# A change to a kernel

A Trainium2 kernel in raw Bass. Each change is traced through the code before it is run; then its result is given, and at the end why.

## The inputs

From the reference program:

~~~python
kernel_name = 'mk_macaron_d2_jaxref_r8_6c8524'
~~~

The reference program's inputs, by name, type and shape:

~~~text
L0_attn_x: float32 [2, 512, 512]
L0_attn_w_attn: float32 [1536, 512]
L0_attn_w_proj: float32 [512, 512]
L0_attn_adapter_wte: float32 [10, 512]
L0_attn_gating: float32 [1]
L0_ffn_W: float32 [512, 512]
L0_ffn_b: float32 [512]
L0_ffn_A: float32 [512, 32]
L0_ffn_Bmat: float32 [32, 512]
L0_ffn_LiMEs: float32 [8, 32]
L1_attn_wq: float32 [4096, 512]
L1_attn_wk: float32 [1024, 512]
L1_attn_wv: float32 [1024, 512]
L1_attn_wo: float32 [512, 4096]
L1_ffn_gate_w: float32 [16, 512]
L1_ffn_w_gate_up: float32 [16, 256, 512]
L1_ffn_w_down: float32 [16, 512, 128]
L1_ffn_shared_w_gate_up: float32 [1024, 512]
L1_ffn_shared_w_down: float32 [512, 512]
~~~

## The kernel

This version passes the check below. Parts that the changes do not touch are left out, as marked.

~~~python
from contextlib import ExitStack
import numpy as np
import concourse.bass as bass
from concourse import mybir
F32 = mybir.dt.float32
F32R = mybir.dt.float32r
BF16 = mybir.dt.bfloat16
U32 = mybir.dt.uint32
ALU = mybir.AluOpType
ACT = mybir.ActivationFunctionType
AX = mybir.AxisListType.X
RMAX = bass.bass_isa.ReduceOp.max
P = 128
B, T, C = 2, 512, 512
NT = B * T // P
TB = T // P
KC = C // P
# ... lines 18 to 21 left out
E0, RANK = 8, 32
NW0 = C + RANK + E0
HALF0 = NW0 // 2
H1, KV1, D1 = 32, 8, 128
G1 = H1 // KV1
E1, MI, SI = 16, 128, 512
# ... lines 28 to 34 stand in the diff
    order += [(None, n) for n in range(TILES)] + [(2, 0), (2, 1)]
    return order + [(3, 0), (3, 1)]
TRI = TB * (TB + 1) // 2
class Stage:
    used = []
    def __init__(self, nc, ctx, name):
# ... lines 41 to 46 left out
    def sb(self, name, shape, dt=F32):
        return self.ctx.enter_context(self.nc.sbuf_tensor(f"{self.name}_{name}", shape, dt))
    def ps(self, name, shape, dt=F32):
        return self.ctx.enter_context(self.nc.psum_tensor(f"{self.name}_{name}", shape, dt))
    def sem(self, name):
        Stage.used.append(self.nc.alloc_semaphore(f"{self.name}_{name}"))
        return Stage.used[-1]
def wait(eng, sem, count):
    if not (isinstance(count, int) and count <= 0):
        eng.wait_ge(sem, count)
# ... lines 57 to 61 left out
def three_passes(pe, out, w_hi, w_lo, m_hi, m_lo, first, last):
    pe.matmul(out, w_hi, m_hi, start=first, stop=False)
    pe.matmul(out, w_hi, m_lo, start=False, stop=False)
    return pe.matmul(out, w_lo, m_hi, start=False, stop=last)
def spread(ap, shape):
    return ap.unsqueeze(len(shape) - 1).broadcast_to(shape)
def load_stage(nc, env, dram):
    with ExitStack() as ctx:
        s = Stage(nc, ctx, "load")
        loaded = s.sem("loaded")
        with nc.Block() as block:
            @block.sync
            def _(sp):
                sp.dma_start(env["ident"][:, :], dram["ident"]).then_inc(loaded, 16)
                sp.dma_start(env["x"][:, :, :], dram["x"].rearrange("(t p) c -> p t c", p=P)).then_inc(loaded, 16)
                sp.wait_ge(loaded, 32)
def layernorm_stage(nc, env, name):
    x, xhi, xlo, ident = env["x"], env["xhi"], env["xlo"], env["ident"]
    with ExitStack() as ctx:
# ... lines 81 to 90 left out
        with nc.Block() as block:
            @block.vector
            def _(dve):
# ... lines 94 to 99 left out
                dve.tensor_scalar(ve[:, :], mv[:, :, 1], 1e-5, None, ALU.add).then_inc(var_ready, 1)
# ... lines 101 to 107 left out
                dve.tensor_scalar(rb[:, :], rc[:, :], -0.5, 1.5, ALU.mult, ALU.add).then_inc(rstd_step, 1)
# ... lines 109 to 111 left out
                for t in range(NT):
                    dve.tensor_scalar(xn[:, t, :], x[:, t, :], mv[:, t, 0:1], rc[:, t:t + 1],
                                      ALU.subtract, ALU.mult).then_inc(xn_ready, 1)
                for n, (h, k) in enumerate(banks):
                    dve.wait_ge(hi_ready, n + 1)
                    dve.tensor_tensor(xlo[:, k, h * T:(h + 1) * T], turned[n][:, :], xhi[:, k, h * T:(h + 1) * T],
                                      ALU.subtract).then_inc(lo_ready, 1)
# ... lines 119 to 133 left out
def lime_ffn_stage(nc, env, dram, name):
    x, xhi, xlo, ident = env["x"], env["xhi"], env["xlo"], env["ident"]
    with ExitStack() as ctx:
        s = Stage(nc, ctx, name)
        w, whi, wlo = s.sb("w", [P, KC, NW0]), s.sb("whi", [P, KC, NW0], F32R), s.sb("wlo", [P, KC, NW0], F32R)
# ... lines 139 to 151 left out
        w_loaded, c_loaded = s.sem("w_loaded"), s.sem("c_loaded")
        al_ready, al_copied, whi_ready, wlo_ready = (s.sem(n) for n in ("al_ready", "al_copied", "whi_ready", "wlo_ready"))
# ... lines 154 to 160 left out
        with nc.Block() as block:
# ... lines 162 to 170 left out
            def _(pe):
# ... lines 172 to 178 left out
                for t in range(NT):
                    if t >= 4:
                        pe.wait_ge(h_taken, t - 3)
                    for half in range(2):
                        out = bank[2 * (t % 4) + half][:, 0:HALF0]
                        cols = slice(half * HALF0, (half + 1) * HALF0)
                        for k in range(KC):
                            tok = slice(t * P, (t + 1) * P)
# ... lines 187 to 223 left out
            def _(dve):
                step = [0]
                def routed(ins):
                    step[0] += 1
                    ins.then_inc(route, 1)
                    dve.wait_ge(route, step[0])
# ... lines 230 to 275 left out
                dve.tensor_tensor(lh[:, :, :], pr[:, :, :], spread(top[:, :, 1], [P, NT, E0]), ALU.subtract).then_inc(gap_ready, 1)
# ... lines 277 to 294 left out
                for t in range(NT):
                    dve.wait_ge(delta_ready, t + 1)
                    dve.tensor_tensor(x[:, t, :], bank[4 + t % 4][:, :], x[:, t, :], ALU.add).then_inc(x_added, 1)
class Norm:
    def __init__(self, s, env, banks):
        self.x, self.xhi, self.xlo, self.ident, self.bank = env["x"], env["xhi"], env["xlo"], env["ident"], banks
# ... lines 301 to 307 left out
        self.order = [(h, k) for h in range(B) for k in range(KC)]
    def vector_rows(self, dve):
# ... lines 310 to 316 left out
        dve.tensor_scalar(ve[:, :], mv[:, :, 1], 1e-5, None, ALU.add).then_inc(self.var_ready, 1)
# ... lines 318 to 324 left out
        dve.tensor_scalar(rb[:, :], rc[:, :], -0.5, 1.5, ALU.mult, ALU.add).then_inc(self.rstd_step, 1)
# ... lines 326 to 328 left out
        for t in range(NT):
            dve.tensor_scalar(self.xn[:, t, :], x[:, t, :], mv[:, t, 0:1], rc[:, t:t + 1], ALU.subtract, ALU.mult).then_inc(self.xn_ready, 1)
    def vector_lo(self, dve):
        for n, (h, k) in enumerate(self.order):
            dve.wait_ge(self.hi_ready, n + 1)
            cols = slice(h * T, (h + 1) * T)
            dve.tensor_tensor(self.xlo[:, k, cols], self.bank[n][:, :], self.xhi[:, k, cols], ALU.subtract).then_inc(self.lo_ready, 1)
    def scalar(self, act):
        act.wait_ge(self.var_ready, 1)
        act.activation(self.sd[:, :], self.ve[:, :], ACT.Sqrt).then_inc(self.std_ready, 1)
        for n, (h, k) in enumerate(self.order):
            act.wait_ge(self.turned_ready, n + 1)
            act.activation(self.xhi[:, k, h * T:(h + 1) * T], self.bank[n][:, :], ACT.Copy).then_inc(self.hi_ready, 1)
# ... lines 342 to 347 left out
def moe_stage(nc, env, dram, name):
    x, xhi, xlo, ident = env["x"], env["xhi"], env["xlo"], env["ident"]
    xd, ys = env["xd"], env["ys"]
    NC = KC * 2 * MI + C
    GU = 2 * MI
    items = moe_items()
    weight_of, users = [], []
    for u, n in items:
        key = ("tile", n) if u is None else ("unit", u)
        if key not in users:
            users.append(key)
        weight_of.append(users.index(key))
    NI, NW = len(items), len(users)
# ... lines 361 to 373 stand in the diff
        ghi, glo = s.sb("ghi", [P, KC, P], F32R), s.sb("glo", [P, KC, P], F32R)
        expert, before = s.sb("expert", [P, E1]), s.sb("before", [P, P])
        tri, ones = s.sb("tri", [P, P], BF16), s.sb("ones", [P, P], BF16)
        lgt = s.sb("lgt", [E1, NT * P])
        lg, ex, pr = s.sb("lg", [P, NT, E1]), s.sb("ex", [P, NT, E1]), s.sb("pr", [P, NT, E1])
        mx, sm, rs = s.sb("mx", [P, NT]), s.sb("sm", [P, NT]), s.sb("rs", [P, NT])
        top, at, atf = s.sb("top", [P, NT, 8]), s.sb("at", [P, NT, 8], U32), s.sb("atf", [P, NT, 8])
        wtop = s.sb("wtop", [P, NT, 2])
        pick = [s.sb(f"pick{n}", [P, NT, E1]) for n in range(2)]
        both = s.sb("both", [P, NT, E1], BF16)
        e128, over, ends, jump = (s.sb(n, [P, E1]) for n in ("e128", "over", "ends", "jump"))
        beyond, closed, spare = s.sb("beyond", [P, E1, TB * B - 1]), s.sb("closed", [P, OVER, E1]), s.sb("spare", [P, OVER])
        place, placed = s.sb("place", [P, NT, E1]), s.sb("placed", [P, NT, E1])
        slotf, slot, owner = s.sb("slotf", [P, 2 * NT]), s.sb("slot", [P, 2 * NT], U32), s.sb("owner", [P, OVER], U32)
        lane, ids = s.sb("lane", [P, P]), s.sb("ids", [P, 2 * NT + 1])
        across, within = s.sb("across", [P, 2 * NT], U32), s.sb("within", [P, 2 * NT], U32)
        acrossf, withinf = s.sb("acrossf", [P, 2 * NT]), s.sb("withinf", [P, 2 * NT])
        lanes, tiles = s.sb("lanes", [P, 2 * NT, P], BF16), s.sb("tiles", [P, 2 * NT, TILES])
# ... lines 392 to 406 stand in the diff
        c_loaded, g_loaded, zeroed, ghi_ready, glo_ready, masks = (s.sem(n) for n in ("c_loaded", "g_loaded", "zeroed", "ghi_ready", "glo_ready", "masks"))
        lt_ready, lt_copied, lp_ready = s.sem("lt_ready"), s.sem("lt_copied"), s.sem("lp_ready")
# ... lines 409 to 420 stand in the diff
        inverse = bank[2]
        down, xt = bank[0:2], bank[2:4]
        left, right = (bank[4], bank[6]), (bank[5], bank[7])
        def part(w, k, which):
            return w[:, k * GU + which * MI:k * GU + (which + 1) * MI]
        def dn(w):
# ... lines 427 to 432 stand in the diff
        def taken(eng, groups):
            if groups > 0:
                wait(eng, y_copied, sum(kinds[:groups]))
                wait(eng, step_added, groups - sum(kinds[:groups]))
        with nc.Block() as block:
# ... lines 438 to 458 stand in the diff
                wait(sp, zeroed, 1)
# ... lines 460 to 530 stand in the diff
                for half in range(2):
                    wait(pe, norm.lo_ready, KC * (half + 1))
                    tok = slice(half * T, (half + 1) * T)
                    for k in range(KC):
                        last = three_passes(pe, lt[half][:, :], ghi[:, k, :], glo[:, k, :], xhi[:, k, tok], xlo[:, k, tok], k == 0, k == KC - 1)
                    last.then_inc(lt_ready, 1)
                wait(pe, lt_copied, 2)
                for t in range(NT):
                    last = pe.transpose(lp[:, t, :], lgt[:, t * P:(t + 1) * P], ident[0:E1, 0:E1])
# ... lines 540 to 560 left out
                for n in range(2 * NT):
                    last = pe.matmul(inverse[:, 0:2 * TILES], lanes[:, n, :], sources[:, n, :, :].rearrange("p a n -> p (a n)"), start=n == 0, stop=n == 2 * NT - 1)
                last.then_inc(inverse_ready, 1)
                step_up(3)
                step_down(2)
                wait(pe, source_ready, 1)
                turn_tokens(0)
                for i in range(LEAD, NI):
# ... lines 569 to 583 stand in the diff
                    else:
                        step_gate(i)
                        step_up(i)
                        step_down(i - 1)
# ... lines 588 to 621 stand in the diff
                split_hi(0)
                split_hi(1)
                wait(act, logit_ready, 1)
                act.activation(ex[:, :, :], lg[:, :, :], ACT.Exp).then_inc(exp_ready, 1)
# ... lines 626 to 673 stand in the diff
                    t, c = divmod(n, 2)
                    wait(pool, combined, n - YG + 1)
                    pool.indirect_dma_start(yg[n % YG], None, ys[:, :], bass.IndirectOffsetOnAxis(ap=slot[:, c * NT + t:c * NT + t + 1], axis=0)).then_inc(gathered[n % YG], 16)
            @block.vector
            def _(dve):
                step = [0]
                written = {}
                joined = [0]
                done = [0] * NI
                def routed(ins):
# ... lines 684 to 695 stand in the diff
                    dve.scalar_tensor_tensor(out=x[:, tile, :], in0=src, scalar=scalar, in1=x[:, tile, :], op0=ALU.mult, op1=ALU.add).then_inc(sem, 1)
                    written[tile] = (sem, count)
# ... lines 698 to 726 stand in the diff
                    wait(dve, y_stored[n % 3], 16 * (n // 3))
                    if n == 0:
                        wait(dve, xn_stored, 16)
                        wait(dve, norm.turned_ready, B * KC)
                    dve.tensor_copy(yb[n % 3], down[d % 2][:, :]).then_inc(y_copied, 1)
                def combine(count):
                    for _ in range(count):
                        n = joined[0]
                        if n < 2 * NT:
                            t, c = divmod(n, 2)
                            wait(dve, gathered[n % YG], 16 * (n // YG + 1))
                            add(t, yg[n % YG], wtop[:, t, c:c + 1], combined, n + 1)
                            joined[0] += 1
                norm.vector_rows(dve)
                wait(dve, ghi_ready, 1)
                dve.tensor_tensor(glo[:, :, :], gw[:, :, :], ghi[:, :, :], ALU.subtract).then_inc(glo_ready, 1)
                norm.vector_lo(dve)
                wait(dve, c_loaded, 16 * 4)
                dve.tensor_scalar(e128[:, :], expert[:, :], float(P), None, ALU.mult).then_inc(route, 1)
                step[0] += 1
                split_lo(0)
                for half in range(2):
                    dve.wait_ge(lt_ready, half + 1)
                    dve.tensor_copy(lgt[:, half * T:(half + 1) * T], lt[half][0:E1, :]).then_inc(lt_copied, 1)
                dve.wait_ge(lp_ready, 1)
                routed(dve.tensor_reduce(mx[:, :], lp, AX, ALU.max))
                dve.tensor_tensor(lg[:, :, :], lp, spread(mx[:, :], [P, NT, E1]), ALU.subtract).then_inc(logit_ready, 1)
# ... lines 754 to 767 left out
                index = expert[:, :].unsqueeze(1).broadcast_to([P, NT, E1])
                for n in range(2):
                    dve.tensor_tensor(pick[n][:, :, :], index, spread(atf[:, :, n], [P, NT, E1]), ALU.is_equal).then_inc(route, 1)
                step[0] += 2
                dve.wait_ge(route, step[0])
                dve.tensor_tensor(both[:, :, :], pick[0][:, :, :], pick[1][:, :, :], ALU.add).then_inc(both_ready, 1)
# ... lines 774 to 809 left out
                dve.tensor_tensor(tiles[:, :, :], lane[:, 0:TILES].unsqueeze(1).broadcast_to([P, 2 * NT, TILES]),
                                  spread(acrossf[:, :], [P, 2 * NT, TILES]), ALU.is_equal).then_inc(route, 1)
                step[0] += 1
                dve.tensor_tensor(lanes[:, :, :], lane[:, :].unsqueeze(1).broadcast_to([P, 2 * NT, P]),
                                  spread(withinf[:, :], [P, 2 * NT, P]), ALU.is_equal).then_inc(sources_ready, 1)
                dve.wait_ge(route, step[0])
                dve.tensor_tensor(sources[:, :, 0, :], tiles[:, :, :], spread(ids[:, 0:2 * NT], [P, 2 * NT, TILES]), ALU.mult).then_inc(sources_ready, 1)
                dve.tensor_scalar(sources[:, :, 1, :], tiles[:, :, :], ids[:, 2 * NT:2 * NT + 1], None, ALU.mult).then_inc(sources_ready, 1)
                product(2)
                add_step(1, 2)
# ... lines 820 to 863 stand in the diff
def gqa_stage(nc, env, dram, name):
    x, xhi, xlo, ident = env["x"], env["xhi"], env["xlo"], env["ident"]
    SCALE = float(D1) ** -0.5
    NU = B * G1
    with ExitStack() as ctx:
        s = Stage(nc, ctx, name)
        parts = {"kv": KC * 2 * D1, "q": G1 * KC * D1, "o": G1 * C}
        pieces = {"kv": 1, "q": G1, "o": G1}
        raw = {k: s.sb(f"{k}raw", [P, n]) for k, n in parts.items()}
        whi = {k: s.sb(f"{k}whi", [P, n], F32R) for k, n in parts.items()}
        wlo = {k: s.sb(f"{k}wlo", [P, n], F32R) for k, n in parts.items()}
        khi, klo = s.sb("khi", [P, B * T], F32R), s.sb("klo", [P, B * T], F32R)
# ... lines 876 to 888 left out
        whi_ready = {k: s.sem(f"{k}whi_ready") for k in parts}
# ... lines 890 to 901 left out
        def col(a, n, w=P):
# ... lines 903 to 914 left out
        with nc.Block() as block:
            @block.sync
            def _(sp):
                for k in ("kv", "q", "o"):
                    sp.dma_start(raw[k][:, :], dram["gqa_" + k][0]).then_inc(loaded[k], 16)
                with sp.Fori(0, LAST) as g:
                    for k in ("kv", "q", "o"):
                        wait(sp, wlo_ready[k], pieces[k] * (g + 1))
                        sp.dma_start(raw[k][:, :], dram["gqa_" + k][bass.ds(g + 1, 1), :, :].rearrange("a p n -> p (a n)")).then_inc(loaded[k], 16)
            @block.tensor
            def _(pe):
# ... lines 926 to 980 left out
                def out_projection(g, u):
# ... lines 982 to 984 left out
                    tok = slice(t * P, (t + 1) * P)
# ... lines 986 to 1054 left out
            def _(act):
                def split_hi(k, n, piece=0):
                    wait(act, loaded[k], 16 * n + 16)
                    w = parts[k] // pieces[k]
                    act.activation(col(whi[k], piece, w), col(raw[k], piece, w), ACT.Copy).then_inc(whi_ready[k], 1)
# ... lines 1060 to 1129 left out
            def _(pool):
                def split_lo(k, n, piece=0):
                    wait(pool, whi_ready[k], pieces[k] * n + piece + 1)
                    w = parts[k] // pieces[k]
                    pool.tensor_tensor(col(wlo[k], piece, w), col(raw[k], piece, w), col(whi[k], piece, w),
                                       ALU.subtract).then_inc(wlo_ready[k], 1)
# ... lines 1136 to 1154 left out
            def _(dve):
# ... lines 1156 to 1172 left out
                def add(g, u):
# ... lines 1174 to 1176 left out
                def inverse(g, u, t):
# ... lines 1178 to 1229 left out
def qkv_block(nc, env, dram, name, q, k, v, ak, av):
    xhi, xlo = env["xhi"], env["xlo"]
    with ExitStack() as ctx:
        s = Stage(nc, ctx, name)
        raw = [s.sb(f"raw{n}", [P, KC, C]) for n in range(2)]
        whi = [s.sb(f"whi{n}", [P, KC, C], F32R) for n in range(2)]
        wlo = [s.sb(f"wlo{n}", [P, KC, C], F32R) for n in range(2)]
# ... lines 1237 to 1243 left out
        whi_ready, wlo_ready, pre_hi_ready, pre_lo_ready = (s.sem(n) for n in ("whi_ready", "wlo_ready", "pre_hi_ready", "pre_lo_ready"))
        rot_ready, turned, summed = s.sem("rot_ready"), s.sem("turned"), s.sem("summed")
        plain_ready, plain_taken = s.sem("plain_ready"), s.sem("plain_taken")
        half = HD0 // 2
# ... lines 1248 to 1250 left out
        with nc.Block() as block:
# ... lines 1252 to 1260 left out
            def _(pe):
                rots = plains = 0
                for c in range(3):
# ... lines 1264 to 1267 left out
                    for t in range(NT + (c > 0)):
# ... lines 1269 to 1273 left out
                        if c < 2 and not adapter:
                            out, ready = rot[rots % 4][:, :], rot_ready
# ... lines 1276 to 1278 left out
                        else:
                            out, ready = plain[plains % 2], plain_ready
# ... lines 1281 to 1335 left out
def heads_block(nc, env, dram, name, q, k, v, ak, av):
    xhi, xlo, ident = env["xhi"], env["xlo"], env["ident"]
# ... lines 1338 to 1346 left out
    with ExitStack() as ctx:
# ... lines 1348 to 1411 left out
        with nc.Block() as block:
# ... lines 1413 to 1430 left out
            def _(pe):
                def turn_pair(u, d, ab, which):
                    m = u.pair(d, ab)
                    src = (qe, ke)[which][ab]
# ... lines 1435 to 1484 left out
                def tokens(u):
                    wait(pe, ot_copied, u.unit(-1) + 1)
                    if u.half(-1):
                        wait(pe, apt_copied, u.group(-1) + 1)
                    else:
                        wait(pe, asub_ready, u.group(-1) + 1)
                    for t in range(TB):
                        last = pe.transpose(misc[:, t * P:(t + 1) * P], ot[:, t * P:(t + 1) * P], ident[:, :])
                    last.then_inc(token_ready, 1)
# ... lines 1494 to 1572 left out
            def _(act):
# ... lines 1574 to 1582 left out
                def exps(u, two):
# ... lines 1584 to 1586 left out
                    for n in range(2):
                        use = 2 * two + n
                        wait(act, across_ready, 12 * u.unit() + use + 1)
                        if kn < 2:
                            dst, src = slab(kn)[:, 2 * n + two % 2, :], across[use % 3][:, 0:w]
                        else:
                            dst, src = slab(kn)[:, 2 * n:2 * n + 2, :], across[use % 3][:, 0:2 * w].rearrange("p (h w) -> p h w", h=2)
# ... lines 1594 to 1632 left out
                src = ak[0:2 * AK, :, :].rearrange("p g (h d) -> p (g h) d", d=HD0)
# ... lines 1634 to 1639 left out
            def _(pool):
                def expand(u, d, ab, which):
                    m, n = u.pair(d, ab), u.group(d)
                    h = (u.half(d) * HU + 2 * ab) * HD0
                    src = (q, k)[which][:, bass.ds(n, 1), :, h:h + 2 * HD0].rearrange("p a t (h d) -> p (a t) h d", d=HD0)
# ... lines 1645 to 1716 left out
            def _(dve):
# ... lines 1718 to 1773 left out
                src = ak[0:2 * AK, :, :].rearrange("p g (h d) -> p (g h) d", d=HD0)
# ... lines 1775 to 1777 left out
                dve.tensor_tensor(ake[:, :, 2, :].bitcast(F32R), src, ake[:, :, 0, :], ALU.subtract).then_inc(ake_step, 2)
                wait(dve, aket_ready, 1)
                dve.tensor_tensor(akt_all[:, :, :].rearrange("p g (a n) -> p (g a) n", n=2 * AK),
                                  misc[:, 0:NG0 * PAIRS * 2 * AK].rearrange("p (a n) -> p a n", n=2 * AK),
                                  pairmask[:, :].unsqueeze(1).broadcast_to([P, NG0 * PAIRS, 2 * AK]), ALU.mult).then_inc(akt_ready, 1)
                pipeline(turn)
def projection_block(nc, env, dram, name):
    x, xhi, xlo = env["x"], env["xhi"], env["xlo"]
    with ExitStack() as ctx:
        s = Stage(nc, ctx, name)
        raw, whi, wlo = s.sb("raw", [P, KC, C]), s.sb("whi", [P, KC, C], F32R), s.sb("wlo", [P, KC, C], F32R)
        bank = [s.ps(f"bank{n}", [P, C]) for n in range(4)]
        loaded, whi_ready, wlo_ready, out_ready, added = (s.sem(n) for n in ("loaded", "whi_ready", "wlo_ready", "out_ready", "added"))
        with nc.Block() as block:
            @block.sync
            def _(sp):
                sp.dma_start(raw[:, :, :], dram["w_proj"]).then_inc(loaded, 16)
            @block.scalar
            def _(act):
                act.wait_ge(loaded, 16)
                act.activation(whi[:, :, :], raw[:, :, :], ACT.Copy).then_inc(whi_ready, 1)
            @block.tensor
            def _(pe):
                pe.wait_ge(wlo_ready, 1)
                for t in range(NT):
                    if t >= 4:
                        pe.wait_ge(added, t - 3)
                    tok = slice(t * P, (t + 1) * P)
# ... lines 1806 to 1810 left out
            def _(dve):
                dve.wait_ge(whi_ready, 1)
                dve.tensor_tensor(wlo[:, :, :], raw[:, :, :], whi[:, :, :], ALU.subtract).then_inc(wlo_ready, 1)
                for t in range(NT):
                    dve.wait_ge(out_ready, t + 1)
                    dve.tensor_tensor(x[:, t, :], bank[t % 4][:, :], x[:, t, :], ALU.add).then_inc(added, 1)
# ... lines 1817 to 1825 left out
def macaron_kernel(nc, dram, out, stages=None):
    with ExitStack() as ctx:
# ... lines 1828 to 1830 left out
        env["xd"] = nc.dram_tensor("rows", (NT * P, C), F32, kind="Internal").ap()
        env["ys"] = nc.dram_tensor("sorted_outs", (TILES * P, C), F32, kind="Internal").ap()
# ... lines 1833 to 1841 left out
def constants():
    f = np.float32
    causal = np.where(np.arange(P)[None, :] <= np.arange(P)[:, None], f(0), f(-3e38)).astype(f)
    theta = (f(1) / f(10000.0) ** (np.arange(0, HD0, 2, dtype=f) / f(HD0))).astype(f)
    angle = np.outer(np.arange(T, dtype=f), theta).astype(f)
    angle = np.concatenate([angle, angle], 1).astype(np.float64)
    sign = np.where(np.arange(HD0) < HD0 // 2, -1.0, 1.0)
    cos, sin = np.cos(angle), np.sin(angle) * sign
    rope = np.stack([cos * 0.25, sin * 0.25, cos, sin]).astype(f).reshape(4, TB, P, HD0).transpose(2, 0, 1, 3)
    rows = np.arange(P)[:, None]
    return {
        "ident": np.eye(P, dtype=f),
        "pair": (rows == (np.arange(P)[None, :] | 1)).astype(f),
# ... lines 1855 to 1861 stand in the diff
        "pairmask": (rows // 64 == np.arange(2 * AK)[None, :] // AK).astype(f),
        "headmask": (np.arange(GH * AK)[:, None] // AK == np.arange(P)[None, :] // HD0).astype(f),
    }
def layout(a):
    def chunked(w):
        return w.T.reshape(-1, P, w.shape[0]).transpose(1, 0, 2)
    gate_up, down = a["L1_ffn_w_gate_up"], a["L1_ffn_w_down"]
    sgu, sdn = a["L1_ffn_shared_w_gate_up"], a["L1_ffn_shared_w_down"]
    units = [np.concatenate([chunked(gate_up[e]).reshape(P, -1), down[e].T], 1) for e in range(E1)]
    for n in range(SI // MI):
        gu = np.concatenate([sgu[n * MI:(n + 1) * MI], sgu[SI + n * MI:SI + (n + 1) * MI]], 0)
        units.append(np.concatenate([chunked(gu).reshape(P, -1), sdn[:, n * MI:(n + 1) * MI].T], 1))
# ... lines 1874 to 1889 left out
def kernel(**inputs):
# ... lines 1891 to 1894 left out
    dram = {n[3:]: nc.dram_tensor(n, v.shape, mybir.dt.from_np(v.dtype), kind="ExternalInput").ap() for n, v in arrays.items()}
# ... lines 1896 to 1899 left out
~~~

## The check

Each version is built for the chip and then run in the instruction-level simulator with its race detector on. The run must end, and the outputs must be finite and agree with the reference within bounds. A version can fail by a data race, a semaphore race, a deadlock, NaN or inf, wrong values, a read of memory that it has not written, or a refusal by the build. The simulator fills memory that was never written with NaN and refuses most reads of bytes that still belong to an earlier tile.

## Change 1, to the kernel above

~~~diff
--- before.py
+++ after.py
@@ -28,7 +28,7 @@
 UNITS = E1 + SI // MI
 OVER = E1 - 1
 TILES = E1 + OVER
-RAW = 6
+RAW = 10
 POOL_COLS = 512
 def moe_items():
     order = [(u, h) for u in range(2) for h in range(2)]
@@ -361,13 +361,15 @@
     fresh = [i == 0 or weight_of[i] != weight_of[i - 1] for i in range(NI)]
     width = [1 if u is None else TB for u, n in items]
     group = [sum(width[:i]) for i in range(NI + 1)]
+    units = {w: u for w, (kind, u) in enumerate(users) if kind == "unit"}
     w_done = [max(group[i + 1] for i in range(NI) if weight_of[i] == w) for w in range(NW)]
     tiles_to = [sum(u is None for u, n in items[:i]) for i in range(NI + 1)]
     steps_to = [i - tiles_to[i] for i in range(NI + 1)]
     item_of = [i for i in range(NI) if items[i][0] is None]
     kinds = [u is None for (u, n), w in zip(items, width) for _ in range(w)]
     LEAD = 4
-    YG = NT - 3
+    YG, XG = NT - 3, 5
+    AHEAD = {TILES - 5: 2, TILES - 3: 3}
     with ExitStack() as ctx:
         s = Stage(nc, ctx, name)
         gw = s.sb("gw", [P, KC, P])
@@ -392,15 +394,14 @@
         sources = s.sb("sources", [P, 2 * NT, 2, TILES], BF16)
         sourcef, source = s.sb("sourcef", [P, TILES]), s.sb("source", [P, TILES], U32)
         raw = [s.sb(f"raw{n}", [P, NC]) for n in range(RAW)]
-        wlo = [s.sb(f"wlo{n}", [P, NC], F32R) for n in range(4)]
-        whi = [s.sb(f"whi{n}", [P, NC], F32R) for n in range(4)]
+        wlo = [s.sb(f"wlo{n}", [P, NC], F32R) for n in range(2)]
+        whi = [s.sb(f"whi{n}", [P, NC], F32R) for n in range(2)]
         sil = [s.sb(f"sil{n}", [P, T]) for n in range(2)]
         prod = [s.sb(f"prod{n}", [P, T]) for n in range(2)]
         ahi = [s.sb(f"ahi{n}", [P, T], F32R) for n in range(2)]
         alo = [s.sb(f"alo{n}", [P, T], F32R) for n in range(2)]
-        xg = [s.sb(f"xg{n}", [P, C]) for n in range(3)]
-        xth = [s.sb(f"xth{n}", [P, C], F32R) for n in range(2)]
-        xtl = [s.sb(f"xtl{n}", [P, C], F32R) for n in range(2)]
+        xg = [s.sb(f"xg{n}", [P, C]) for n in range(XG)]
+        xts = [s.sb(f"xts{n}", [P, C]) for n in range(2)]
         bank = [s.ps(f"bank{n}", [P, 512]) for n in range(8)]
         norm = Norm(s, env, bank)
         yb, yg = [norm.xn[:, n, :] for n in range(3)], [norm.xn[:, n, :] for n in range(3, NT)]
@@ -409,12 +410,12 @@
         route, logit_ready, exp_ready = s.sem("route"), s.sem("logit_ready"), s.sem("exp_ready")
         both_ready, rank_ready, owner_ready = (s.sem(n) for n in ("both_ready", "rank_ready", "owner_ready"))
         xn_stored, sources_ready, inverse_ready, source_ready = (s.sem(n) for n in ("xn_stored", "sources_ready", "inverse_ready", "source_ready"))
-        w_loaded, xg_loaded = [s.sem(f"w_loaded{n}") for n in range(RAW)], [s.sem(f"xg_loaded{n}") for n in range(3)]
+        w_loaded, xg_loaded = [s.sem(f"w_loaded{n}") for n in range(RAW)], [s.sem(f"xg_loaded{n}") for n in range(XG)]
         whi_ready, wlo_pool, wlo_dve = s.sem("whi_ready"), s.sem("wlo_pool"), s.sem("wlo_dve")
         gate_ready, up_ready, sil_ready, prod_ready = (s.sem(n) for n in ("gate_ready", "up_ready", "sil_ready", "prod_ready"))
-        act_ready, ahi_ready, alo_ready, down_ready, step_added, combined = (s.sem(n) for n in ("act_ready", "ahi_ready", "alo_ready", "down_ready", "step_added", "combined"))
-        xt_ready, xth_ready, xtl_ready = (s.sem(n) for n in ("xt_ready", "xth_ready", "xtl_ready"))
-        y_copied = s.sem("y_copied")
+        ahi_ready, alo_ready, down_ready, step_added, combined = (s.sem(n) for n in ("ahi_ready", "alo_ready", "down_ready", "step_added", "combined"))
+        xt_ready, xts_ready = s.sem("xt_ready"), s.sem("xts_ready")
+        y_copied, xg_cleared = s.sem("y_copied"), s.sem("xg_cleared")
         y_stored = [s.sem(f"y_stored{n}") for n in range(3)]
         gathered = [s.sem(f"gathered{n}") for n in range(YG)]
         lt, lp, rank = bank[0:2], bank[2][:, 0:NT * E1].rearrange("p (t e) -> p t e", e=E1), bank[3]
@@ -427,6 +428,14 @@
             return w[:, KC * GU:NC]
         def is_tile(i):
             return items[i][0] is None
+        def is_unit(w):
+            return users[w][0] == "unit"
+        def emptied(eng, w):
+            if w >= 0 and is_unit(w):
+                wait(eng, wlo_pool, units[w] + 1)
+                wait(eng, wlo_dve, units[w] + 1)
+            else:
+                freed(eng, w)
         def freed(eng, w):
             if w >= 0:
                 wait(eng, down_ready, w_done[w])
@@ -438,21 +447,10 @@
             @block.sync
             def _(sp):
                 def load(w):
-                    if w >= NW:
-                        return
-                    wait(sp, wlo_pool, w - RAW + 1)
-                    wait(sp, wlo_dve, w - RAW + 1)
-                    kind, n = users[w]
-                    if kind == "unit":
-                        src = dram["moe_w"][E1 + n]
-                    elif n < E1:
-                        src = dram["moe_w"][n]
-                    else:
-                        if n == E1:
-                            wait(sp, owner_ready, 1)
-                        e = sp.value_load(owner[0:1, n - E1:n - E1 + 1], min_val=0, max_val=E1 - 1)
-                        src = dram["moe_w"][bass.ds(e, 1), :, :].rearrange("a p n -> p (a n)")
-                    sp.dma_start(raw[w % RAW][:, :], src).then_inc(w_loaded[w % RAW], 16)
+                    if 0 <= w < NW and (is_unit(w) or users[w][1] < E1):
+                        emptied(sp, w - RAW)
+                        kind, n = users[w]
+                        sp.dma_start(raw[w % RAW][:, :], dram["moe_w"][E1 + n if kind == "unit" else n]).then_inc(w_loaded[w % RAW], 16)
                 def store(n):
                     wait(sp, y_copied, n + 1)
                     sp.dma_start(ys[n * P:(n + 1) * P, :], yb[n % 3]).then_inc(y_stored[n % 3], 16)
@@ -460,71 +458,68 @@
                 sp.dma_start(gw[:, :, 0:E1], dram["gate_w"]).then_inc(g_loaded, 16)
                 for tile, src in ((expert, "expert"), (before, "before"), (lane, "lane"), (ids, "ids")):
                     sp.dma_start(tile[:, :], dram[src]).then_inc(c_loaded, 16)
-                load(0)
-                load(1)
+                for w in range(4):
+                    load(w)
                 wait(sp, norm.xn_ready, NT)
                 sp.dma_start(xd.rearrange("(t p) c -> p t c", p=P), norm.xn[:, :, :]).then_inc(xn_stored, 16)
-                for w in range(2, RAW + 2):
+                for w in range(4, RAW + LEAD // B):
                     load(w)
-                for i in range(NI):
+                for i in range(LEAD, NI):
                     if fresh[i]:
-                        load(weight_of[i] + RAW + 2)
-                    if is_tile(i):
-                        store(items[i][1])
+                        load(weight_of[i] - 1 + RAW)
+                    if is_tile(i - 1):
+                        store(items[i - 1][1])
                 for n in range(3):
                     wait(sp, y_stored[n], 16 * len(range(n, TILES, 3)))
             @block.tensor
             def _(pe):
                 def step_half(i, which):
-                    w, half, out = weight_of[i], items[i][1], (left, right)[which][i % 2]
+                    u, half, out = items[i][0], items[i][1], (left, right)[which][i % 2]
                     for k in range(KC):
-                        last = three_passes(pe, out[:, :], part(whi[w % 4], k, which), part(wlo[w % 4], k, which),
+                        last = three_passes(pe, out[:, :], part(whi[u % 2], k, which), part(wlo[u % 2], k, which),
                                             xhi[:, k, half * T:(half + 1) * T], xlo[:, k, half * T:(half + 1) * T], k == 0, k == KC - 1)
                     last.then_inc((gate_ready, up_ready)[which], 1)
                 def begin(i):
-                    wait(pe, wlo_pool, weight_of[i] + 1)
-                    wait(pe, wlo_dve, weight_of[i] + 1)
+                    if is_tile(i):
+                        wait(pe, w_loaded[weight_of[i] % RAW], 16 * (weight_of[i] // RAW + 1))
+                    else:
+                        wait(pe, wlo_pool, units[weight_of[i]] + 1)
+                        wait(pe, wlo_dve, units[weight_of[i]] + 1)
                     wait(pe, prod_ready, i - 1)
                 def step_gate(i):
                     begin(i)
                     step_half(i, 0)
                 def step_up(i):
-                    wait(pe, alo_ready, i - 1)
                     step_half(i, 1)
                 def step_down(i):
-                    w = weight_of[i]
-                    wait(pe, alo_ready, i + 1)
+                    u = items[i][0]
+                    wait(pe, alo_ready, steps_to[i] + 1)
                     for t in range(TB):
                         n = group[i] + t
                         taken(pe, n - 1)
                         if i == 0:
                             wait(pe, lt_copied, 2)
                         tok = slice(t * P, (t + 1) * P)
-                        three_passes(pe, down[n % 2][:, :], ahi[i % 2][:, tok], alo[i % 2][:, tok], dn(whi[w % 4]), dn(wlo[w % 4]), True, True).then_inc(down_ready, 1)
+                        three_passes(pe, down[n % 2][:, :], ahi[i % 2][:, tok], alo[i % 2][:, tok], dn(whi[u % 2]), dn(wlo[u % 2]), True, True).then_inc(down_ready, 1)
                 def turn_tokens(n):
-                    wait(pe, xg_loaded[n % 3], 16 * (n // 3 + 1))
-                    wait(pe, xtl_ready, n - 1)
+                    wait(pe, xg_loaded[n % XG], 16 * (n // XG + 1))
+                    wait(pe, xts_ready, n - 1)
                     for k in range(KC):
-                        last = pe.transpose(xt[n % 2][:, k * P:(k + 1) * P], xg[n % 3][:, k * P:(k + 1) * P], ident[:, :])
+                        last = pe.transpose(xt[n % 2][:, k * P:(k + 1) * P], xg[n % XG][:, k * P:(k + 1) * P], ident[:, :])
                     last.then_inc(xt_ready, 1)
                 def tile_up(i):
                     n, w = items[i][1], weight_of[i]
                     begin(i)
-                    wait(pe, xtl_ready, n + 1)
-                    for k in range(KC):
-                        col = slice(k * P, (k + 1) * P)
-                        last = three_passes(pe, left[i % 2][:, 0:GU], xth[n % 2][:, col], xtl[n % 2][:, col],
-                                            whi[w % 4][:, k * GU:(k + 1) * GU], wlo[w % 4][:, k * GU:(k + 1) * GU], k == 0, k == KC - 1)
-                    last.then_inc(up_ready, 1)
-                def turn_act(i):
-                    wait(pe, prod_ready, i + 1)
-                    wait(pe, alo_ready, i - 1)
-                    pe.transpose(right[i % 2][:, 0:P], prod[i % 2][:, 0:P], ident[:, :]).then_inc(act_ready, 1)
+                    wait(pe, xts_ready, n + 1)
+                    for which, out, ready in ((0, left[i % 2], gate_ready), (1, right[i % 2], up_ready)):
+                        for k in range(KC):
+                            last = pe.matmul(out[:, 0:P], part(raw[w % RAW], k, which), xts[n % 2][:, k * P:(k + 1) * P], start=k == 0, stop=k == KC - 1)
+                        last.then_inc(ready, 1)
                 def tile_down(i):
                     w, n = weight_of[i], group[i]
-                    wait(pe, alo_ready, i + 1)
+                    wait(pe, prod_ready, i + 1)
                     taken(pe, n - 1)
-                    three_passes(pe, down[n % 2][:, :], ahi[i % 2][:, 0:P], alo[i % 2][:, 0:P], dn(whi[w % 4]), dn(wlo[w % 4]), True, True).then_inc(down_ready, 1)
+                    pe.matmul(down[n % 2][:, :], prod[i % 2][:, 0:P], dn(raw[w % RAW]), start=True, stop=True).then_inc(down_ready, 1)
                 norm.tensor(pe)
                 wait(pe, ghi_ready, 1)
                 wait(pe, glo_ready, 1)
@@ -569,15 +564,12 @@
                     if is_tile(i):
                         if items[i][1] + 1 < TILES:
                             turn_tokens(items[i][1] + 1)
-                        if is_tile(i - 1):
-                            turn_act(i - 1)
                         tile_up(i)
                         if is_tile(i - 1):
                             tile_down(i - 1)
                         else:
                             step_down(i - 1)
                     elif is_tile(i - 1):
-                        turn_act(i - 1)
                         step_gate(i)
                         tile_down(i - 1)
                         step_up(i)
@@ -588,34 +580,27 @@
                 step_down(NI - 1)
             @block.scalar
             def _(act):
-                def split_hi(w):
-                    if w < NW:
-                        wait(act, w_loaded[w % RAW], 16 * (w // RAW + 1))
-                        freed(act, w - 4)
-                        act.activation(whi[w % 4][:, :], raw[w % RAW][:, :], ACT.Copy).then_inc(whi_ready, 1)
+                def split_hi(u):
+                    w = users.index(("unit", u))
+                    wait(act, w_loaded[w % RAW], 16 * (w // RAW + 1))
+                    if u >= 2:
+                        freed(act, users.index(("unit", u - 2)))
+                    act.activation(whi[u % 2][:, :], raw[w % RAW][:, :], ACT.Copy).then_inc(whi_ready, 1)
                 def silu(i):
-                    if is_tile(i):
-                        wait(act, up_ready, i + 1)
-                        wide, src = MI, left[i % 2][:, 0:MI]
-                    else:
-                        wait(act, gate_ready, steps_to[i] + 1)
-                        wide, src = T, left[i % 2][:, :]
+                    wide = P if is_tile(i) else T
+                    wait(act, gate_ready, i + 1)
                     wait(act, prod_ready, i - 1)
-                    act.activation(sil[i % 2][:, 0:wide], src, ACT.Silu).then_inc(sil_ready, 1)
+                    act.activation(sil[i % 2][:, 0:wide], left[i % 2][:, 0:wide], ACT.Silu).then_inc(sil_ready, 1)
                 def act_hi(i):
                     if i >= 2:
                         wait(act, down_ready, group[i - 1])
-                    if is_tile(i):
-                        wait(act, act_ready, tiles_to[i] + 1)
-                        act.activation(ahi[i % 2][:, 0:P], right[i % 2][:, 0:P], ACT.Copy).then_inc(ahi_ready, 1)
-                    else:
-                        wait(act, prod_ready, i + 1)
-                        act.activation(ahi[i % 2][:, :], prod[i % 2][:, :], ACT.Copy).then_inc(ahi_ready, 1)
-                def tokens_hi(n):
+                    wait(act, prod_ready, i + 1)
+                    act.activation(ahi[i % 2][:, :], prod[i % 2][:, :], ACT.Copy).then_inc(ahi_ready, 1)
+                def tokens_copy(n):
                     wait(act, xt_ready, n + 1)
                     if n >= 2:
                         wait(act, up_ready, item_of[n - 2] + 1)
-                    act.activation(xth[n % 2][:, :], xt[n % 2][:, :], ACT.Copy).then_inc(xth_ready, 1)
+                    act.activation(xts[n % 2][:, :], xt[n % 2][:, :], ACT.Copy).then_inc(xts_ready, 1)
                 wait(act, g_loaded, 16)
                 act.activation(ghi[:, :, :], gw[:, :, :], ACT.Copy).then_inc(ghi_ready, 1)
                 norm.scalar(act)
@@ -626,48 +611,55 @@
                 for i in range(LEAD):
                     silu(i)
                     act_hi(i)
-                    if fresh[i]:
-                        split_hi(weight_of[i] + 2)
-                tokens_hi(0)
+                tokens_copy(0)
                 for i in range(LEAD, NI):
                     if is_tile(i) and items[i][1] + 1 < TILES:
-                        tokens_hi(items[i][1] + 1)
-                    if is_tile(i - 1):
-                        act_hi(i - 1)
-                    if fresh[i]:
-                        split_hi(weight_of[i] + 2)
+                        tokens_copy(items[i][1] + 1)
                     silu(i)
+                    if is_tile(i) and items[i][1] in AHEAD:
+                        split_hi(AHEAD[items[i][1]])
                     if not is_tile(i):
                         act_hi(i)
             @block.gpsimd
             def _(pool):
-                def split_lo(w):
-                    if w < NW:
-                        wait(pool, whi_ready, w + 1)
-                        freed(pool, w - 4)
-                        cols = slice(0, POOL_COLS)
-                        pool.tensor_tensor(wlo[w % 4][:, cols], raw[w % RAW][:, cols], whi[w % 4][:, cols], ALU.subtract).then_inc(wlo_pool, 1)
+                def split_lo(u):
+                    w = users.index(("unit", u))
+                    wait(pool, whi_ready, u + 1)
+                    if u >= 2:
+                        freed(pool, users.index(("unit", u - 2)))
+                    cols = slice(0, POOL_COLS)
+                    pool.tensor_tensor(wlo[u % 2][:, cols], raw[w % RAW][:, cols], whi[u % 2][:, cols], ALU.subtract).then_inc(wlo_pool, 1)
                 def tokens(n):
-                    wait(pool, xt_ready, n - 2)
-                    pool.indirect_dma_start(xg[n % 3][:, :], None, xd[:, :], bass.IndirectOffsetOnAxis(ap=source[:, n:n + 1], axis=0)).then_inc(xg_loaded[n % 3], 16)
+                    wait(pool, xt_ready, n - XG + 1)
+                    pool.indirect_dma_start(xg[n % XG][:, :], None, xd[:, :], bass.IndirectOffsetOnAxis(ap=source[:, n:n + 1], axis=0), bounds_check=NT * P - 1, oob_is_err=False).then_inc(xg_loaded[n % XG], 16)
+                def load(w):
+                    if w < NW and not is_unit(w) and users[w][1] >= E1:
+                        n = users[w][1] - E1
+                        emptied(pool, w - RAW)
+                        if n == 0:
+                            wait(pool, owner_ready, 1)
+                        pool.indirect_dma_start(raw[w % RAW][:, :], None, dram["moe_w"].rearrange("e p n -> (e p) n"),
+                                                bass.IndirectOffsetOnAxis(ap=owner[:, n:n + 1], axis=0), bounds_check=E1 * P - 1, oob_is_err=False).then_inc(w_loaded[w % RAW], 16)
                 pool.memset(gw[:, :, :], 0.0).then_inc(zeroed, 1)
                 pool.memset(ones[:, :], 1.0).then_inc(masks, 1)
+                for n in range(XG):
+                    pool.memset(xg[n][:, :], 0.0).then_inc(xg_cleared, 1)
                 wait(pool, c_loaded, 16 * 4)
                 pool.tensor_copy(tri[:, :], before[:, :]).then_inc(masks, 1)
                 split_lo(0)
                 split_lo(1)
-                for i in range(LEAD):
-                    if fresh[i]:
-                        split_lo(weight_of[i] + 2)
                 wait(pool, source_ready, 1)
                 wait(pool, xn_stored, 16)
-                for n in range(3):
+                wait(pool, xg_cleared, XG)
+                for n in range(XG):
                     tokens(n)
                 for i in range(LEAD, NI):
-                    if is_tile(i) and items[i][1] + 3 < TILES:
-                        tokens(items[i][1] + 3)
-                    if fresh[i]:
-                        split_lo(weight_of[i] + 2)
+                    if is_tile(i):
+                        if items[i][1] + XG < TILES:
+                            tokens(items[i][1] + XG)
+                        load(weight_of[i] - 1 + RAW)
+                        if items[i][1] in AHEAD:
+                            split_lo(AHEAD[items[i][1]])
                 for n in range(3):
                     wait(pool, y_stored[n], 16 * len(range(n, TILES, 3)))
                 for n in range(2 * NT):
@@ -684,12 +676,13 @@
                     step[0] += 1
                     ins.then_inc(route, 1)
                     dve.wait_ge(route, step[0])
-                def split_lo(w):
-                    if w < NW:
-                        wait(dve, whi_ready, w + 1)
-                        freed(dve, w - 4)
-                        cols = slice(POOL_COLS, NC)
-                        dve.tensor_tensor(wlo[w % 4][:, cols], raw[w % RAW][:, cols], whi[w % 4][:, cols], ALU.subtract).then_inc(wlo_dve, 1)
+                def split_lo(u):
+                    w = users.index(("unit", u))
+                    wait(dve, whi_ready, u + 1)
+                    if u >= 2:
+                        freed(dve, users.index(("unit", u - 2)))
+                    cols = slice(POOL_COLS, NC)
+                    dve.tensor_tensor(wlo[u % 2][:, cols], raw[w % RAW][:, cols], whi[u % 2][:, cols], ALU.subtract).then_inc(wlo_dve, 1)
                 def add(tile, src, scalar, sem, count):
                     if tile in written:
                         wait(dve, *written[tile])
@@ -698,29 +691,21 @@
                 def product(i):
                     wait(dve, sil_ready, i + 1)
                     wait(dve, up_ready, i + 1)
-                    if i >= 2 and is_tile(i - 2):
-                        wait(dve, act_ready, tiles_to[i - 1])
-                    wait(dve, alo_ready, i - 1)
-                    wide = MI if is_tile(i) else T
-                    src = left[i % 2][:, MI:GU] if is_tile(i) else right[i % 2][:, :]
-                    dve.tensor_tensor(prod[i % 2][:, 0:wide], sil[i % 2][:, 0:wide], src, ALU.mult).then_inc(prod_ready, 1)
-                def act_lo(i):
-                    wait(dve, ahi_ready, i + 1)
                     if i >= 2:
                         wait(dve, down_ready, group[i - 1])
-                    wide, src = (P, right[i % 2][:, 0:P]) if is_tile(i) else (T, prod[i % 2][:, :])
-                    dve.tensor_tensor(alo[i % 2][:, 0:wide], src, ahi[i % 2][:, 0:wide], ALU.subtract).then_inc(alo_ready, 1)
+                    wide = P if is_tile(i) else T
+                    dve.tensor_tensor(prod[i % 2][:, 0:wide], sil[i % 2][:, 0:wide], right[i % 2][:, 0:wide], ALU.mult).then_inc(prod_ready, 1)
+                def act_lo(i):
+                    wait(dve, ahi_ready, steps_to[i] + 1)
+                    if i >= 2:
+                        wait(dve, down_ready, group[i - 1])
+                    dve.tensor_tensor(alo[i % 2][:, :], prod[i % 2][:, :], ahi[i % 2][:, :], ALU.subtract).then_inc(alo_ready, 1)
                 def add_step(i, count=TB):
                     for t in range(count):
                         n = group[i] + done[i]
                         done[i] += 1
                         wait(dve, down_ready, n + 1)
                         add(items[i][1] * TB + n - group[i], down[n % 2][:, :], 0.5, step_added, n + 1 - sum(kinds[:n]))
-                def tokens_lo(n):
-                    wait(dve, xth_ready, n + 1)
-                    if n >= 2:
-                        wait(dve, up_ready, item_of[n - 2] + 1)
-                    dve.tensor_tensor(xtl[n % 2][:, :], xt[n % 2][:, :], xth[n % 2][:, :], ALU.subtract).then_inc(xtl_ready, 1)
                 def keep(i):
                     n, d = items[i][1], group[i]
                     wait(dve, down_ready, d + 1)
@@ -820,44 +805,42 @@
                 act_lo(2)
                 add_step(1, 2)
                 wait(dve, inverse_ready, 1)
-                routed(dve.tensor_scalar(sourcef[:, :], inverse[:, 0:TILES], float(P), None, ALU.mult))
+                routed(dve.tensor_scalar(sourcef[:, :], inverse[:, 0:TILES], float(NT * NT), float(P), ALU.add, ALU.mult))
                 routed(dve.tensor_tensor(sourcef[:, :], inverse[:, TILES:2 * TILES], sourcef[:, :], ALU.add))
                 dve.tensor_copy(source[:, :], sourcef[:, :]).then_inc(source_ready, 1)
-                split_lo(2)
                 routed(dve.tensor_tensor(closed[:, :, :], ends[:, :].unsqueeze(1).broadcast_to([P, OVER, E1]),
                                          spread(expert[:, 0:OVER], [P, OVER, E1]), ALU.is_le))
                 routed(dve.tensor_reduce(spare[:, :], closed[:, :, :], AX, ALU.add))
-                routed(dve.tensor_scalar(spare[:, :], spare[:, :], float(E1 - 1), None, ALU.min))
+                routed(dve.tensor_scalar(spare[:, :], spare[:, :], float(P), None, ALU.mult))
+                routed(dve.tensor_scalar(spare[:, :], spare[:, :], ids[:, 2 * NT:2 * NT + 1], None, ALU.add))
                 dve.tensor_copy(owner[:, :], spare[:, :]).then_inc(owner_ready, 1)
                 product(3)
                 act_lo(3)
                 add_step(2)
-                split_lo(3)
-                tokens_lo(0)
                 ends_at = item_of[-1]
                 for i in range(LEAD, NI):
-                    if is_tile(i) and items[i][1] + 1 < TILES:
-                        tokens_lo(items[i][1] + 1)
-                    if is_tile(i - 1):
-                        act_lo(i - 1)
-                    if fresh[i]:
-                        split_lo(weight_of[i] + 2)
                     if is_tile(i):
-                        product(i)
                         if is_tile(i - 1):
                             keep(i - 1)
                         else:
                             add_step(i - 1)
+                        product(i)
+                        if items[i][1] in AHEAD:
+                            split_lo(AHEAD[items[i][1]])
                     else:
                         if is_tile(i - 1):
                             keep(i - 1)
                         product(i)
+                        if i > ends_at + 1:
+                            combine(1)
                         act_lo(i)
-                        if i >= ends_at + 3:
+                        if i == ends_at + 1:
                             combine(3)
+                        elif i == NI - 1:
+                            combine(2)
                         if not is_tile(i - 1):
                             add_step(i - 1)
-                            if i > ends_at:
+                            if i > ends_at and i < NI - 1:
                                 combine(4)
                 add_step(NI - 1)
                 combine(2 * NT)
@@ -1855,7 +1838,7 @@
         "odd": np.stack([np.arange(P) % 2, -(np.arange(P) % 2)], 1).astype(f),
         "before": (rows < np.arange(P)[None, :]).astype(f),
         "lane": np.broadcast_to(np.arange(P, dtype=f), (P, P)),
-        "ids": np.concatenate([np.broadcast_to(np.tile(np.arange(NT, dtype=f), 2), (P, 2 * NT)), rows.astype(f)], 1),
+        "ids": np.concatenate([np.broadcast_to(np.tile(np.arange(NT, dtype=f) - f(NT * NT), 2), (P, 2 * NT)), rows.astype(f)], 1),
         "expert": np.broadcast_to(np.arange(E1, dtype=f), (P, E1)),
         "causal": causal,
         "rope": rope,
~~~

### Trace

1. The diff in order.
 - Constants: `RAW` 6→10, `XG` = 5, `AHEAD` = {26: 2, 28: 3}.
 - SBUF: ten `raw`, two each of `whi`/`wlo`, five `xg`, two F32 `xts` in place of `xth`/`xtl`.
 - Semaphores: ten `w_loaded`, five `xg_loaded`; `act_ready`, `xth_ready` and `xtl_ready` go; `xts_ready` and `xg_cleared` come.
 - SP: `load` handles units and the first 16 tiles only, through `emptied`; preload and loop ranges change.
 - PE: tile items use plain fp32 matmuls on `raw`, `xts`, `prod`, with gate in `left` and up in `right`.
 - ACT: unit-indexed splits, `tokens_copy`.
 - Pool: `xg` memsets, bounded token gathers, bounded weight gathers by `owner`.
 - DVE: reordered products, source index offset by 64 tiles, `owner` scaled to rows.
 - Host: `ids` shifted by -64.

2. Space. NC = 4·256+512 = 1536 fp32 = 6144 B. Before there were 6+8 = 14 such buffers, and after there are 10+4 = 14. Token buffers were 3+4 = 7 of 2048 B and are now 5+2 = 7. There is no growth. Semaphores rise by 4+2-3+2 = 5; the total over all stages is not printed.

3. Item table. `TILES` = 16+15 = 31. Items 0..3 are units 0,0,1,1, items 4..34 are tiles 0..30, and items 35..38 are units 2,2,3,3. So NI = 39. Weights are w0 = unit 0, w1 = unit 1, w2..w32 = tiles 0..30, w33 and w34 = units 2 and 3. NW = 35.

4. Matmul operands. `part(raw[w % RAW], k, which)` is [128,128] F32 and `xts` is F32, so both sides agree. The output is [MI, tokens] in `out[:, 0:P]`. `prod` then serves as the stationary [MI, tokens] operand against `dn(raw)` [128,512], which fills one bank. The orientation needs no transpose, so dropping `turn_act` is consistent.

5. Can a matmul overwrite `right[i%2]` early, now that `step_up` has lost its `alo_ready` wait? The last reader of that bank is now `product(i-2)`, and `wait(pe, prod_ready, i - 1)` in `begin` covers it. For `prod`, `product(i)` waits `down_ready, group[i - 1]`, which counts the downs of items 0..i-2. For `xts`, `tokens_copy(n)` waits `up_ready, item_of[n - 2] + 1`. Each reuse has its line.

6. Source indices. A match gives (t-64+64)·128+p. An empty slot gives 64·128 = 8192, above `NT * P - 1` = 1023, so it is skipped. The values -64..-57 are integers that bf16 holds exactly. Skipped rows of `xg` hold the memset zeros or an older tile, and `wait(pool, xg_cleared, XG)` orders the memsets before the gathers.

7. Owners. `spare` reaches at most 16, so rows run to 16·128+127. Values of 2048 and above exceed `E1 * P - 1` and are skipped. The destination slot then keeps weights from ten places earlier, which were written. Every partition of `owner` is now read; whether `ends` is equal on all partitions rests on lines left out.

8. SP preload, run by hand. `for w in range(4)` loads 0..3. Then `range(4, RAW + LEAD // B)` with B = 2 is `range(4, 12)`, so w = 4..11. For w = 10, `emptied(sp, 0)` waits for unit 0's low parts; for w = 11, `emptied(sp, 1)` waits both counters at 2. Then w11 goes to `raw[1]` with +16 on `w_loaded[1]`.

9. First trip of the SP loop. i = 4 has `fresh[4]` true and `weight_of[4]` = 2. `load(weight_of[i] - 1 + RAW)` is load(2-1+10) = load(11). Is w11 filtered out? It is tile 9: `users[11][1] < E1` holds, and the guard remembers nothing of earlier loads. `emptied(sp, 1)` already holds. The trip loads before it would store, so no store comes between. A second `dma_start` into `raw[1]` follows directly behind the first, with another +16 on `w_loaded[1]`.

10. Does anything order the two writes? SP waits on no `w_loaded` between them. Both are issued from SP, but the Trainium skill's DMA page says that two DMAs through the same engine or queue are not ordered and that only a completion-semaphore wait orders them. The second transfer is also unordered with the reader: PE at i = 13 (w11) waits `w_loaded[1]` ≥ 16·(11//10+1) = 32. Unit 1 gave 16, and either copy, or a mixture of engine increments from both, supplies the other 16. PE may then read `raw[1]` while a copy is still writing it.

11. Later trips. i = 5 gives load(12), guarded by `freed(sp, 2)`, and from there each w appears once. Pool starts at weight 9 with load(18) and ends with w32. SP takes w33 at weight 24 and w34 at weight 25. Only w11 is doubled. Its surplus persists: w21 waits for 48, which the duplicate alone supplies, so PE could read `raw[1]` before Pool's gather of w21 lands. w31 waits for 64 with the same surplus. The same counts make a semaphore race, since different increments can meet one wait.

12. Progress. PE at tile i does `tile_up(i)` then `tile_down(i-1)`, and DVE does `keep(i-1)` then `product(i)`. SP's load at i waits for the downs of item i-1, then stores i-1. No cycle appears. `split_hi(2)` at tile 26 comes after w33 was requested at tile 22, and `split_hi(3)` at tile 28 after w34 was requested at tile 23.

13. Weighing. The doubled load of w11 is certain on every schedule. Both copies carry the same bytes, so values may well come out right, which leaves the race detector to object. Its first point is the pair of unordered writes to `raw[1]`, ahead of the ambiguous wait for 32 at i = 13 and the premature 48 for w21. The forecast is a data race on `raw[1]`, with a semaphore race on `w_loaded[1]` as the alternative report.

Verdict before the run: it fails with a data race (chance of passing: 5 in 100).

### Result

The version failed with a data race.

~~~text
RaceCondition: Single-core race (core 0)
WRITE(st3_raw1) without proper synchronization with prior op WRITE(st3_raw1) that updates st3_w_loaded1 to 32, but this WRITE only waited on st3_w_loaded1 >= 16 since its last clear or decrement (2 increments before that are not counted). Both are SDMA packets (numbered per (queue, engine) ring, over the whole run, in the order their producers registered them): prior is packets on HWDGE queue of SP (qSPDynamicHW) engines 0,1,2,3,4,5,6,7,8,9,10,11,12,13,14,15 (#173 on engine 0); current is packets on HWDGE queue of SP (qSPDynamicHW) engines 0,1,2,3,4,5,6,7,8,9,10,11,12,13,14,15 (#174 on engine  [cut]
Prior Instruction I-6895 :  SP DMACopy wait:S[st3_wlo_dve]>=2 out=[dt.float32@st3_raw1_set:[[1536, 128], [1, 1536]]] in=[dt.float32@in_moe_w_set+1769472:[[1536, 128], [1, 1536]]] queue=qSPDynamicHW mode=Copy oob_is_err=True cce_op=AluOpType.bypass single_packet=False ant_dge_precooked=True  update:S[st3_w_loaded1]+=16
Current Instruction I-6898 :  SP DMACopy wait:S[st3_wlo_dve]>=2 out=[dt.float32@st3_raw1_set:[[1536, 128], [1, 1536]]] in=[dt.float32@in_moe_w_set+1769472:[[1536, 128], [1, 1536]]] queue=qSPDynamicHW mode=Copy oob_is_err=True cce_op=AluOpType.bypass single_packet=False ant_dge_precooked=True  update:S[st3_w_loaded1]+=16
~~~

## Trying a fix

Step 9 found it: I-6895 and I-6898 are the two loads of w11 into `st3_raw1`; the prior one takes `st3_w_loaded1` to 32, the current has only 16 behind it. The preload must stop at w10, since removing the loop's load would disturb its regular offset.

~~~diff
--- before.py
+++ after.py
@@ -463,5 +463,5 @@
                 wait(sp, norm.xn_ready, NT)
                 sp.dma_start(xd.rearrange("(t p) c -> p t c", p=P), norm.xn[:, :, :]).then_inc(xn_stored, 16)
-                for w in range(4, RAW + LEAD // B):
+                for w in range(4, RAW + 1):
                     load(w)
                 for i in range(LEAD, NI):
~~~

The preload now ends with w10, and the trip at i = 4 issues load(11) once, behind `wlo_pool` and `wlo_dve` at 2. Then `w_loaded[1]` gets 16 each from w1, w11, w21 and w31, which matches the waits for 16, 32, 48 and 64. No space or semaphore is added. The remaining risk is a fault that the early stop hid: the bounded gathers, the shifted `ids` in left-out lines, or the late unit splits. Chance of passing: 84 in 100.

The patched version stopped with an error in the simulator.

~~~text
RuntimeError: Attempt to update semaphore #136 st3_w_loaded8 in software dma but it must start at 0 and instead its value is 16
~~~

### A second try, on top of the first

The run got past the race on `st3_raw1`; another fault, hidden by it, now shows. The first patch was needed but is not enough. SP's load of w8 raises `st3_w_loaded8`, semaphore #136, to 16. At weight 9 Pool's `load` issues its first gather, w18, with 18 % 10 = 8, on that same semaphore. That is the software DMA which must find 0 and finds 16. The Trainium skill's DMA page gives the rule: a dedicated semaphore, 0 at first DMA use. The change set this off by moving the `owner` loads to Pool but keeping `w_loaded`. Pool reuses every slot: w19 follows w9, w20 to w27 follow w10 to w17. Pool therefore needs its own ten semaphores, and PE and ACT must count each issuer's loads separately.

~~~diff
--- before.py
+++ after.py
@@ -417,4 +417,5 @@
         xt_ready, xts_ready = s.sem("xt_ready"), s.sem("xts_ready")
         y_copied, xg_cleared = s.sem("y_copied"), s.sem("xg_cleared")
+        w_gathered = [s.sem(f"w_gathered{n}") for n in range(RAW)]
         y_stored = [s.sem(f"y_stored{n}") for n in range(3)]
         gathered = [s.sem(f"gathered{n}") for n in range(YG)]
@@ -431,4 +432,9 @@
         def is_unit(w):
             return users[w][0] == "unit"
+        def by_pool(w):
+            return not is_unit(w) and users[w][1] >= E1
+        def arrived(eng, w):
+            sems = w_gathered if by_pool(w) else w_loaded
+            wait(eng, sems[w % RAW], 16 * sum(by_pool(v) == by_pool(w) for v in range(w % RAW, w + 1, RAW)))
         def emptied(eng, w):
             if w >= 0 and is_unit(w):
@@ -482,5 +488,5 @@
                 def begin(i):
                     if is_tile(i):
-                        wait(pe, w_loaded[weight_of[i] % RAW], 16 * (weight_of[i] // RAW + 1))
+                        arrived(pe, weight_of[i])
                     else:
                         wait(pe, wlo_pool, units[weight_of[i]] + 1)
@@ -583,5 +589,5 @@
                 def split_hi(u):
                     w = users.index(("unit", u))
-                    wait(act, w_loaded[w % RAW], 16 * (w // RAW + 1))
+                    arrived(act, w)
                     if u >= 2:
                         freed(act, users.index(("unit", u - 2)))
@@ -640,5 +646,5 @@
                             wait(pool, owner_ready, 1)
                         pool.indirect_dma_start(raw[w % RAW][:, :], None, dram["moe_w"].rearrange("e p n -> (e p) n"),
-                                                bass.IndirectOffsetOnAxis(ap=owner[:, n:n + 1], axis=0), bounds_check=E1 * P - 1, oob_is_err=False).then_inc(w_loaded[w % RAW], 16)
+                                                bass.IndirectOffsetOnAxis(ap=owner[:, n:n + 1], axis=0), bounds_check=E1 * P - 1, oob_is_err=False).then_inc(w_gathered[w % RAW], 16)
                 pool.memset(gw[:, :, :], 0.0).then_inc(zeroed, 1)
                 pool.memset(ones[:, :], 1.0).then_inc(masks, 1)
~~~

Each `w_gathered` now starts at 0 and only Pool's gathers raise it: w18 waits for 16 and w28 for 32 on slot 8. On `w_loaded`, w33 and w34 wait for 48, their third SP load in slots 3 and 4. Reuse of `raw` still goes through `emptied`. Ten more semaphores could exceed the pool, whose total is not printed. A fault in the skipped rows or the shifted `ids` may remain, but passing is likelier. Chance of passing: 80 in 100.

The patched version passed the check.

The run confirms both patches together, in the simulator; the patched version was not run on a chip. The range patch also ran alone and exposed the second fault. The semaphore patch never ran without it. They cure both faults and cost ten semaphores. Correction: "must stop at w10" is too strong. Starting SP's loop at `LEAD + 1` drops only the repeated load and keeps the `- 1 + RAW` offset, since the trip at i = 4 stores nothing. Also, the first try's "16 each from w1, w11, w21 and w31" needed one semaphore to serve SP and Pool, which the second run refused for slot 8.

## Why change 1 failed

Two rules decide the case. A write by a later DMA is not ordered after an earlier DMA's write, even on one queue. A wait on the first one's completion semaphore orders them, as the Trainium skill's DMA page says, whether the issuing engine makes it itself or waits on work that came after another engine's such wait, as `emptied` does. Here the two loops issue the same load with no such wait between them. The second rule is that a semaphore raised by software DMA starts at 0, so the loads that the change moved to Pool cannot take up a semaphore that SP has already raised and that is not back at 0.

In the original kernel the ranges met cleanly: the preload ended at w = 7 and the loop, from i = 0, began at load(8). SP also issued every weight load, the `owner` ones included, so each `w_loaded` had one issuer.

On a chip both copies carry equal bytes, but the surplus 16 satisfies w21's wait for 48 before Pool's gather lands. Stale weights are possible there; whether timing exposes them is not run.

The trace in hindsight. Steps 8 and 9 decided the first fault, and step 10 showed that no wait stands between the two writes; these three hold.

The trace missed the second fault. Step 11 has Pool begin with load(18) and counts its gathers on `w_loaded` beside SP's loads, without asking whether a software DMA may take over that semaphore. Its count for w21 is right, but the simulator would refuse the earlier gather of w18 first, so that early read could not have been its report.

In the patched version the surplus is gone as well: w11 waits for 32 on `w_loaded`, w21 for 16 and w31 for 32 on `w_gathered`. Step 7 is not exact in saying that a skipped slot keeps weights from ten places earlier: where the gathers of w18 and w28 are both skipped, slot 8 still holds w8, which was written. The step left the partition equality of `ends` to omitted lines. The patches leave that arithmetic alone, and the step 12 schedule too apart from the removed load and the semaphores of Pool's loads, so the pass supports both in the simulator.

To carry over. When a prefetch depth or a loop's start changes, write out the last index of the preload and the first index of the steady loop, and check that they neither overlap nor leave a gap. A doubled DMA also leaves a surplus in its semaphore that weakens every later wait on that slot. When loads move to another issuing engine, check which DMAs raise each semaphore: a software DMA needs one that starts at 0, and the waits then count each issuer's loads apart.
